# A change to a kernel

A Trainium2 kernel in raw Bass. Each change is traced through the code before it is run; then its result is given, and at the end why.

## The inputs

From the reference program:

~~~python
kernel_name = 'mk_prb_d2_jaxref_r8_c2f5c0'
~~~

The reference program's inputs, by name, type and shape:

~~~text
L0_attn_x: float32 [4, 512, 256]
L0_attn_wq: float32 [256, 256]
L0_attn_bq: float32 [256]
L0_attn_wk: float32 [256, 256]
L0_attn_bk: float32 [256]
L0_attn_wv: float32 [256, 256]
L0_attn_bv: float32 [256]
L0_attn_wo: float32 [256, 256]
L0_attn_bo: float32 [256]
L0_ffn_router_weight: float32 [32, 256]
L0_ffn_e_bias: float32 [32]
L0_ffn_Wg: float32 [32, 176, 256]
L0_ffn_Wu: float32 [32, 176, 256]
L0_ffn_Wd: float32 [32, 256, 176]
L0_ffn_sWg: float32 [352, 256]
L0_ffn_sWu: float32 [352, 256]
L0_ffn_sWd: float32 [256, 352]
L1_attn_Wq: float32 [16, 256]
L1_attn_Wk: float32 [16, 256]
L1_attn_Wog: float32 [256, 256]
L1_attn_Wig: float32 [256, 256]
L1_attn_g_weight: float32 [256]
L1_ffn_gate_weight: float32 [8, 256]
L1_ffn_gate_w: float32 [8, 176, 256]
L1_ffn_up_w: float32 [8, 176, 256]
L1_ffn_down_w: float32 [8, 256, 176]
L1_ffn_sh_gate_w: float32 [352, 256]
L1_ffn_sh_up_w: float32 [352, 256]
L1_ffn_sh_down_w: float32 [256, 352]
~~~

## The kernel

This version passes the check below. Parts that the changes do not touch are left out, as marked.

~~~python
from contextlib import ExitStack
import numpy as np
import concourse.bass as bass
from concourse import mybir
F32 = mybir.dt.float32
F32R = mybir.dt.float32r
ALU = mybir.AluOpType
ACT = mybir.ActivationFunctionType
AX_X = mybir.AxisListType.X
P = 128
D = 256
KD = D // P
BATCH, SEQ = 4, 512
T = BATCH * SEQ
BLK = 512
NBLK = T // BLK
NT = T // P
HEAD = 16
LN_EPS = 1e-5
E0, G0, F0 = 32, 8, 176
# ... lines 21 to 26 left out
KC0, KC1 = 2 * E0 + 1, 2 * E1 + 1
# ... lines 28 to 30 left out
C_ID, C_HEADS, C_CAUSAL, C_START, C_TRI = 0, P, 2 * P, 3 * P, 3 * P + SEQ
C_ALL = C_TRI + G0 * G0 + G1 * G1 + E1 * E1 + 2
C_EPS, C_TINY = C_ALL - 2, C_ALL - 1
C_HSEL = C_ALL
C_ALL += 2 * (D // HEAD)
TINY = 1e-8
V_BQ, V_BO, V_GW, V_ROUTE0 = 0, 2, 4, 6
# ... lines 38 to 49 stand in the diff
ROUTE_AT = LOGITS_AT + 1
# ... lines 51 to 57 stand in the diff
SW = D + D // HEAD
R_BKV, R_EB = 0, 2 * D
R_ALL = R_EB + E0
class Phase:
    def __init__(self, layer, half, first):
        self.layer, self.half, self.first = layer, half, first
        self.tiles = (TILES0, TILES1)[layer]
        self.kc = (KC0, KC1)[layer]
        self.pairs = (self.tiles - 1) // 2
        self.rest = self.tiles - 2 * self.pairs
        self.peel = {0: COMB0_AT // 4 + 1, 1: HALF_DONE // 4 + 1}.get(2 * layer + half, self.pairs)
        self.last = first + self.tiles
PHASES = []
# ... lines 71 to 76 left out
    half = int(ph.layer == 1)
# ... lines 78 to 80 left out
def build(nc, x_t, x_nat, w_attn, vecs, rows, consts, w_gla, moe0, moe1, expand0, expand1, out_t):
    with ExitStack() as ctx:
# ... lines 83 to 86 left out
        def f(ap):
            return ap.bitcast(F32)
        banks = ctx.enter_context(nc.psum_tensor("banks", [P, 8, BLK], F32))
        bank = [banks[:, i, :] for i in range(8)]
        x = sb("x", [P, KD, T])
        xn = sb("xn", [P, KD, T])
        xn_hi = sb("xn_hi", [P, KD, T], F32R)
        xn_lo = sb("xn_lo", [P, KD, T], F32R)
        square = sb("square", [P, 2, KD, BLK])
        std = sb("std", [P, 2, BLK])
        x_tok = x[:].rearrange("p k (c j d) -> p (k c) j d", c=2, d=D)
        turned = square[:].rearrange("p a k n -> p (a k n)").rearrange("p (q j d) -> p q j d", j=2, d=D)
        bn = sb("bn", [P, NT, 6])
        mean_var = sb("mean_var", [P, NT, 2])
        rstd = sb("rstd", [P, NT])
        cst = sb("cst", [P, C_ALL])
# ... lines 103 to 110 left out
        w_raw = sb("w_raw", [P, 2, 3 * D])
# ... lines 112 to 115 left out
        e_raw = sb("e_raw", [P, 2, P])
# ... lines 117 to 171 left out
        const_made = sem("const_made")
        raw_in = [sem(f"raw_in{b}") for b in range(2)]
        x_t_in = sem("x_t_in")
        token_tp = sem("token_tp")
        var_done = sem("var_done")
        std_done = sem("std_done")
        nat_normed = sem("nat_normed")
        norm_tp = sem("norm_tp")
        normed = sem("normed")
        norm_hi = sem("norm_hi")
        norm_lo = sem("norm_lo")
# ... lines 183 to 185 left out
        score_done = sem("score_done")
        comb_done = sem("comb_done")
        comb_tp = sem("comb_tp")
        comb_t_done = sem("comb_t_done")
# ... lines 190 to 197 left out
        q_biased = sem("q_biased")
# ... lines 199 to 204 left out
        state_masked = sem("state_masked")
# ... lines 206 to 208 left out
        attn_nat = sem("attn_nat")
# ... lines 210 to 213 left out
        attn_done = sem("attn_done")
# ... lines 215 to 217 left out
        gu_lo_done = sem("gu_lo_done")
        dn_hi_done = sem("dn_hi_done")
        dn_lo_done = sem("dn_lo_done")
# ... lines 221 to 223 left out
        down_mm = sem("down_mm")
# ... lines 225 to 229 left out
        acc_read = sem("acc_read")
# ... lines 231 to 234 left out
        tokens_out = sem("tokens_out")
# ... lines 236 to 263 left out
        def blk(c):
            return slice(c * BLK, (c + 1) * BLK)
        @block.sync
        def _(sp):
            def tokens_in(c):
                sp.dma_start(x_tok[:, c], x_nat[blk(c), :].rearrange("(j p) d -> p j d", p=P))\
                    .then_inc(x_in[c], 16)
            tokens_in(0)
            sp.dma_start(cst[:], consts).then_inc(const_in, 16)
            tokens_in(1)
            sp.dma_start(vec[:], vecs).then_inc(const_in, 16)
            sp.dma_start(row[:], rows.partition_broadcast(P)).then_inc(const_in, 16)
# ... lines 276 to 287 stand in the diff
                    sp.dma_start(w1_raw[:], w_gla).then_inc(small_in, 16)
                for m in range(2):
                    n = ph.first + m
                    if n >= 2:
# ... lines 292 to 308 stand in the diff
                    sp.wait_ge(gu_lo_done, n - 1)
                    load_tile(ph, n, ph.tiles - 1)
            for half in range(2):
                for a in range(4):
                    kd, c = a // 2, 2 * half + a % 2
                    sp.wait_ge(acc_read, 8 + 4 * half + a + 1)
                    if half == 0:
                        sp.wait_ge(y_added, c + 1)
                    sp.dma_start(out_t[:, kd, blk(c)], x[:, kd, blk(c)]).then_inc(stored, 16)
            sp.wait_ge(stored, 16 * 8)
        @block.gpsimd
        def _(pool):
            nc.gpsimd.memset(mean_w[:], 1.0 / D)
            nc.gpsimd.memset(ones[:], 1.0)
            nc.gpsimd.memset(state[:], 0.0).then_inc(const_made, 1)
            nc.gpsimd.memset(f(kv_hi[:, :, 2 * D:2 * D + 2]), 1.0).then_inc(const_made, 1)
            nc.gpsimd.memset(f(kv_lo[:, :, 2 * D:2 * D + 2]), 0.0).then_inc(const_made, 1)
            nc.gpsimd.memset(f(zero[:]), 0.0).then_inc(const_made, 1)
# ... lines 327 to 330 left out
            for n, (hi, lo, raw) in enumerate(parts):
                nc.gpsimd.tensor_copy(hi, raw).then_inc(small_hi_done, 1)
                pool.wait_ge(small_hi_done, n + 1)
                nc.gpsimd.tensor_tensor(lo, raw, f(hi), ALU.subtract).then_inc(small_lo_done, 1)
# ... lines 335 to 338 left out
            def attention_parts(b):
                if b >= 1:
                    pool.wait_ge(state_mm, 2 * b)
                for t in range(4 * b, 4 * b + 4):
                    pool.wait_ge(kv_biased, t + 1)
                    v = (slice(None), t % 4, slice(D, 2 * D))
                    split(kv_hi[v], kv_lo[v], kv[v], value_hi_done, t + 1)
                k = (slice(None), slice(None), slice(0, D))
                pool.wait_ge(kv_full, b + 1)
                split(kv_hi[k], kv_lo[k], kv[k], kv_hi_done, b + 1).then_inc(kv_lo_done, 1)
                pool.wait_ge(q_full, b + 1)
# ... lines 350 to 355 stand in the diff
                pool.wait_ge(attn_hi_done, b + 1)
                nc.gpsimd.tensor_tensor(a_lo[:, :, b % 2, :], xn[:, :, blk(b)], f(a_hi[:, :, b % 2, :]),
                                        ALU.subtract).then_inc(attn_lo_done, 1)
            for b in range(BATCH):
                attention_parts(b)
                if b >= 1:
                    output_low(b - 1)
# ... lines 363 to 369 stand in the diff
                    pool.wait_ge(norm_hi, n)
                    nc.gpsimd.tensor_tensor(xn_lo[:, :, cols], xn[:, :, cols], f(xn_hi[:, :, cols]),
                                            ALU.subtract).then_inc(norm_lo, 1)
            pool.wait_ge(attn_nat, NT)
            for z in (q_bd[:], k_bd[:], e_bd[:], f(kq_hi[:]), f(kq_lo[:])):
                last = nc.gpsimd.memset(z, 0.0)
            last.then_inc(pool_chain, 1)
            norm_parts(0)
# ... lines 378 to 386 left out
            pool.wait_ge(pool_chain, 2 + BATCH)
            for b in range(BATCH):
                own = (slice(None), slice(None), slice(None), b, slice(32 * b, 32 * b + HEAD))
                nc.gpsimd.tensor_tensor(kq_lo[own], raw, f(kq_hi[own]), ALU.subtract).then_inc(small_lo_done, 1)
# ... lines 391 to 403 left out
            for c in range(NBLK + 1):
                if c < NBLK:
# ... lines 406 to 408 left out
                    nc.gpsimd.tensor_tensor(a_lo[:, :, c % 2, :], xn[:, :, blk(c)], f(a_hi[:, :, c % 2, :]),
                                            ALU.subtract).then_inc(o_lo_done, 1)
# ... lines 411 to 415 left out
        def _(pe):
# ... lines 417 to 420 left out
                return pe.matmul(out, wl[wsl], mh[msl], start=False, stop=stop, skip_group_check=True)
            XN = (xn_hi, xn_lo)
            W0, WO = (w0_hi, w0_lo), (wo_hi, wo_lo)
            KQ, OG = (kq_hi, kq_lo), (og_hi, og_lo)
# ... lines 425 to 432 stand in the diff
                                          x_tok[:, c, j, k * P:(k + 1) * P], cst[:, C_ID:C_ID + P])
                mm.then_inc(norm_tp, 1)
            def logits(tiles, to, n_e, v0):
                for t in tiles:
                    at = t % 8 * n_e
                    for k in range(KD):
                        mm = pe.matmul(to[:, at:at + P], xn[:, k, t * P:(t + 1) * P],
                                       vec[:, v0 + k * P:v0 + (k + 1) * P], start=k == 0, stop=k == 1)
# ... lines 441 to 474 stand in the diff
                mm.then_inc(kv_mm, 1)
            def query_product(b, m):
                if m == 0:
                    pe.wait_ge(kv_biased, 4 * b + 4)
                else:
                    pe.wait_ge(q_biased, 2 * b + 1)
                for k in range(KD):
                    mm = three(side, W0, (everything, k, slice(m * P, m * P + P)),
                               XN, (everything, k, blk(b)), k == 0, k == 1)
                mm.then_inc(q_mm, 1)
            def state_product(b, hb):
                pe.wait_ge(kv_lo_done, b + 1)
# ... lines 487 to 495 stand in the diff
                mm.then_inc(state_mm, 1)
            def ratio_product(t):
                b, j = t // 4, t % 4
                pe.wait_ge(state_lo_done, b + 1)
                pe.wait_ge(q_lo_done, b + 1)
                if j:
                    pe.wait_ge(attn_nat, t)
# ... lines 503 to 509 stand in the diff
                mm.then_inc(ratio_mm, 1)
            def attn_turn(b, k):
# ... lines 512 to 519 stand in the diff
                mm.then_inc(attn_tp, 1)
            def out_product(b, m, start):
                pe.wait_ge(attn_lo_done, b + 1)
                for k in range(KD):
                    mm = three(bank[4 + 2 * m + b % 2][:], WO, (everything, k, slice(m * P, m * P + P)),
                               (a_hi, a_lo), (everything, k, b % 2, everything), start and k == 0, False)
                mm.then_inc(projected, 1)
            def step0(n, end):
                b, m = n // FRAME, n % FRAME
                if b < BATCH and m < QUERY_AT:
# ... lines 530 to 535 stand in the diff
                    state_product(b, end)
                elif b >= 1 and m == TURN_AT:
                    attn_turn(b - 1, end)
                elif 2 <= b < BATCH and m == OUT_PARTS_AT:
                    out_product(b - 2, end, False)
                elif n == COMB0_AT:
                    pe.wait_ge(comb_done, 2)
                    if end == 0:
                        pe.wait_ge(attn_done, 2 * BATCH)
                    else:
                        pe.wait_ge(comb_t_done, 3)
                    combine_turn(2 + end, KC0, side)
            def turn_tokens(half, q):
                if q == 0:
                    pe.wait_ge(acc_read, 4 * (half + 1))
                    if half == 1:
                        pe.wait_ge(comb_t_done, NBLK + 2)
                else:
                    pe.wait_ge(tokens_out, QUARTERS * half + q)
                for j in range(2):
                    t = 8 * half + 2 * q + j
                    for k in range(KD):
                        mm = pe.transpose(side[:, j * D + k * P:j * D + (k + 1) * P],
# ... lines 559 to 565 stand in the diff
                else:
                    pe.wait_ge(normed, n)
                for k in range(KD):
                    for j in range(2):
                        mm = pe.transpose(side[:, (2 * k + j) * P:(2 * k + j + 1) * P],
# ... lines 571 to 577 stand in the diff
                else:
                    pe.wait_ge(gla_act, 1)
                for b in range(BATCH):
                    for k in range(KD):
                        mm = three(side[:], KQ, (everything, k, w, b, everything),
                                   XN, (everything, k, blk(b)), b == 0 and k == 0, b == 3 and k == 1)
                mm.then_inc(gla_kq_mm, 1)
            def combine1(half, s):
                c = 2 * half + s
                pe.wait_ge(comb_done, 3 + half)
                if s == 1:
                    pe.wait_ge(comb_t_done, NBLK + c)
# ... lines 590 to 592 left out
            def chunk_front(i):
                pe.wait_ge(chunk_in, i + 1)
                if i == 0:
                    pe.wait_ge(gla_ready, 1)
                    pe.wait_ge(comb_t_done, 2 * NBLK)
# ... lines 598 to 603 left out
                pe.transpose(side[:, D:D + P], e_bd[:, i].rearrange("p b s -> p (b s)"),
                             cst[:, C_ID:C_ID + P]).then_inc(v_tp, 1)
                pe.matmul(side[:, D + P:D + 2 * P], k_bd[:, i].rearrange("p b s -> p (b s)"),
                          q_bd[:, i].rearrange("p b s -> p (b s)"), start=True, stop=True).then_inc(sc_mm, 1)
            def chunk_back(i):
# ... lines 609 to 614 left out
                for m in range(KD):
# ... lines 616 to 618 left out
                    mm = pe.matmul(o, s_st[:, i % 2, m * P:(m + 1) * P],
                                   q_bd[:, i].rearrange("p b s -> p (b s)"), start=False, stop=True,
                                   skip_group_check=True)
                mm.then_inc(o_mm, 1)
            def mean_square(c):
# ... lines 624 to 626 left out
                for t in range(4 * c, 4 * c + 4):
                    j = t % 4
                    for k in range(KD):
                        mm = pe.matmul(side[:, t:t + P], square[:, c % 2, k, j * P:(j + 1) * P],
                                       mean_w[:], start=k == 0, stop=k == 1)
                mm.then_inc(ms_mm, 1)
# ... lines 633 to 639 left out
            def gate_product(c, m):
# ... lines 641 to 645 left out
                for k in range(KD):
                    three(side[:], OG, (everything, k, slice(D + m * P, D + m * P + P)),
                          XN, (everything, k, blk(c)), k == 0, False)
                for k in range(KD):
                    mm = three(side[:], OG, (everything, k, slice(m * P, m * P + P)),
# ... lines 651 to 662 stand in the diff
                elif half == 1 and KQ_AT <= n < KQ_AT + 2:
                    recurrence_product(n - KQ_AT)
                elif half == 1 and CHUNKS_AT <= n < MEAN_AT:
                    chunk_front(n - CHUNKS_AT)
                elif half == 1 and MEAN_AT <= n < OUT_AT:
                    mean_square(n - MEAN_AT)
                elif half == 1 and OUT_AT <= n < OUT_AT + 3 * NBLK:
# ... lines 670 to 677 left out
            def unit_front(ph, i, tb, ub, beside=False):
                par, s, u, tile = tb % 2, ub % 2, 4 * i + ub, 2 * i + tb
                toks = blk(2 * ph.half + s)
                pe.wait_ge(gu_lo_done, tile + 1)
                if needed(u):
                    pe.wait_ge(weighted, u)
                pe.matmul(bank[2][:], e_sel[0:ph.kc, par, :], comb_t[0:ph.kc, toks],
                          start=True, stop=True).then_inc(cw_mm, 1)
                if needed(u):
                    pe.wait_ge(silu_done, u)
                for k in range(KD):
                    mm = three(bank[0][:], (w_gu_hi, w_gu_lo), (everything, par, slice(k * P, k * P + P)),
                               XN, (everything, k, toks), k == 0, k == 1)
                mm.then_inc(gate_mm, 1)
                if beside:
                    step(ph, ub, 0)
                if needed(u):
                    pe.wait_ge(hid_done, u)
                for k in range(KD):
                    mm = three(bank[1][:], (w_gu_hi, w_gu_lo), (everything, par, slice(D + k * P, D + k * P + P)),
                               XN, (everything, k, toks), k == 0, k == 1)
                mm.then_inc(up_mm, 1)
            def unit_down(ph, i, tb, ub, last=False):
                par, s, u, tile = tb % 2, ub % 2, 4 * i + ub, 2 * i + tb
                pe.wait_ge(dn_lo_done, tile + 1)
                pe.wait_ge(h_lo_done, u + 1)
                for m in range(KD):
                    mm = three(bank[4 + 2 * m + s][:], (w_dn_hi, w_dn_lo), (everything, par, slice(m * P, m * P + P)),
                               (h_hi, h_lo), (everything, s, everything), False, last)
                mm.then_inc(down_mm, 1)
            def step(ph, u, end):
                n = aside(ph, u)
                if ph is PHASES[0]:
                    step0(u, end)
                elif end == 0:
# ... lines 713 to 715 left out
            def experts(ph, begin):
                t0 = ph.first
                def two_tiles(i, tb, ub, beside=False):
                    for j in range(4):
                        unit_front(ph, i, tb + (j + 1) // 2, ub + j + 1, beside)
# ... lines 721 to 727 stand in the diff
                    two_tiles(0, t0 + 2 * i, 2 * t0 + 4 * i, True)
                if ph.peel < ph.pairs:
                    with pe.Fori(ph.peel, ph.pairs) as i:
                        two_tiles(i, t0, 2 * t0)
                beside = ph.layer == 1
# ... lines 733 to 743 stand in the diff
            def begin_half1():
                for m in range(KD):
                    for s in range(2):
                        pe.wait_ge(acc_read, 2 * m + s + 1)
                        out_product(2 + s, m, True)
# ... lines 749 to 768 stand in the diff
            def norm_std(c):
                act.wait_ge(var_done, c + 1)
                nc.scalar.activation(rstd[:, 4 * c:4 * c + 4], mean_var[:, 4 * c:4 * c + 4, 1], ACT.Sqrt,
                                     bias=cst[:, C_EPS:C_EPS + 1]).then_inc(std_done, 1)
            def norm_parts(c):
                act.wait_ge(norm_tp, c + 1)
                nc.scalar.copy(xn[:, :, blk(c)], banks[:, 4 + 2 * (c % 2):6 + 2 * (c % 2), :]).then_inc(normed, 1)
                act.wait_ge(normed, c + 1)
                nc.scalar.copy(xn_hi[:, :, blk(c)], xn[:, :, blk(c)]).then_inc(norm_hi, 1)
# ... lines 778 to 799 stand in the diff
                act.wait_ge(q_min, 2 * b + 2)
                nc.scalar.activation(q_exp, q_exp, ACT.Exp).then_inc(q_exped, 1)
            def attn_evac(b, k):
                act.wait_ge(attn_tp, 2 * b + k + 1)
                nc.scalar.copy(xn[:, k, blk(b)], side).then_inc(attn_done, 1)
            def attn_high(b):
                act.wait_ge(attn_done, 2 * b + 2)
                if b >= 2:
                    act.wait_ge(projected, 2 * (b - 1))
# ... lines 809 to 814 stand in the diff
                    attn_evac(b - 1, end)
                if n == COMB0_AT:
                    comb_copy(2 + end, 2 + end, KC0, side)
                if b >= 1 and m == OUT_PARTS_AT and end == 1:
                    attn_high(b - 1)
            def chunk_act(i):
# ... lines 821 to 823 left out
                nc.scalar.copy(v_nat[:, i % 2, :], side[:, 0:D])
                nc.scalar.copy(ke[:, i % 2, :], side[:, D:D + P]).then_inc(v_done, 1)
            def o_out(i):
                act.wait_ge(o_mm, i + 1)
                act.wait_ge(s_done, i + 1)
                for m in range(KD):
                    cp = nc.scalar.copy(
                        xn[:, m, :].rearrange("p (b c s) -> p c b s", b=BATCH, s=CH)[:, i],
                        side[:, D + m * P:D + (m + 1) * P].rearrange("p (b s) -> p b s", b=BATCH))
                cp.then_inc(o_done, 1)
            def o_square(c):
# ... lines 835 to 837 left out
                nc.scalar.activation(square[:, c % 2], xn[:, :, blk(c)], ACT.Square).then_inc(osq_done, 1)
            def o_high(c):
                if c >= 2:
                    act.wait_ge(go_mm, 2 * (c - 1))
                nc.scalar.copy(a_hi[:, :, c % 2, :], xn[:, :, blk(c)]).then_inc(o_hi_done, 1)
# ... lines 843 to 848 stand in the diff
                    nc.scalar.copy(turned[:, q], side.rearrange("p (j d) -> p j d", d=D)).then_inc(tokens_out, 1)
                elif n == STD_AT:
                    act.wait_ge(var_done, NBLK + half + 1)
                    nc.scalar.activation(rstd[:, tiles], mean_var[:, tiles, 1], ACT.Sqrt, bias=eps)\
# ... lines 853 to 859 stand in the diff
                    if half == 1:
                        act.wait_ge(gla_kq_mm, 1)
                        nc.scalar.activation(rec_q[:], side[:], ACT.Silu).then_inc(gla_act, 1)
                    act.wait_ge(score_done, 3 + half)
                    nc.scalar.activation(pick[:, tiles, 0:E1], score[:, tiles, 0:E1], ACT.Exp)\
                        .then_inc(softmax_exp, 1)
                elif COMB_AT <= n < HALF_DONE:
                    c = 2 * half + n - COMB_AT
                    comb_copy(c, NBLK + c, KC1, side)
                elif half == 1 and n == KQ_AT + 1:
                    act.wait_ge(gla_kq_mm, 2)
                    nc.scalar.activation(rec_k[:], side[:], ACT.Sigmoid).then_inc(gla_act, 1)
                    act.wait_ge(gla_act, 2)
                    nc.scalar.activation(std[:, 0, :], rec_k[:], ACT.Sigmoid, scale=-1.0).then_inc(gla_act, 1)
                elif half == 1 and CHUNKS_AT <= n < MEAN_AT:
                    chunk_act(n - CHUNKS_AT)
                elif half == 1 and n == OUT_AT - 1:
                    act.wait_ge(ms_mm, NBLK)
                    nc.scalar.activation(rstd[:], side[:, 0:NT], ACT.Sqrt, bias=eps).then_inc(rms_std, 1)
# ... lines 879 to 902 left out
            def split_gu(ph, i, tb):
                par = tb % 2
                act.wait_ge(raw_in[par], 32 * i + 32 * (tb // 2 + 1))
                if needed(4 * i + 2 * tb - 2):
                    act.wait_ge(up_mm, 4 * i + (2 * tb - 2))
                nc.scalar.copy(e_sel[0:ph.kc, par, :], e_raw[0:ph.kc, par, :]).then_inc(gu_hi_done, 1)
                nc.scalar.copy(w_gu_hi[:, par, :], w_raw[:, par, 0:2 * D]).then_inc(gu_hi_done, 1)
            def split_dn(i, tb):
# ... lines 911 to 913 left out
                nc.scalar.copy(w_dn_hi[:, par, :], w_raw[:, par, 2 * D:3 * D]).then_inc(dn_hi_done, 1)
            def unit(ph, ph_next, i, tb, ub, beside=False):
# ... lines 916 to 919 left out
                nc.scalar.activation(gate[:, s, :], bank[0][:], ACT.Silu).then_inc(silu_done, 1)
# ... lines 921 to 930 left out
                nc.scalar.copy(h_hi[:, s, :], gate[:, s, :]).then_inc(h_hi_done, 1)
                if beside:
                    step(ph, ub, 1)
            def experts(ph):
                t0 = ph.first
# ... lines 936 to 954 left out
        def _(dve):
            links = [0]
            def link(ins):
                links[0] += 1
                ins.then_inc(chain, 1)
                dve.wait_ge(chain, links[0])
# ... lines 961 to 963 left out
            def stats(tiles, tokens):
                for n, t in enumerate(tiles):
                    last = v.bn_stats(bn[:, t, :], tokens(n))
                link(last)
                for t in tiles:
                    last = v.bn_aggr(mean_var[:, t, :], bn[:, t, :])
                return last
            def normalise(tiles, tokens):
                for n, t in enumerate(tiles):
                    last = v.tensor_scalar(tokens(n), tokens(n), mean_var[:, t, 0:1], rstd[:, t:t + 1],
                                           ALU.subtract, ALU.mult)
                last.then_inc(nat_normed, 1)
            def norm_stats(c):
                dve.wait_ge(x_in[c], 16)
                stats(range(4 * c, 4 * c + 4), lambda j: x_tok[:, c, j, :]).then_inc(var_done, 1)
            def norm_apply(c):
                dve.wait_ge(std_done, c + 1)
                link(v.reciprocal(rstd[:, 4 * c:4 * c + 4], rstd[:, 4 * c:4 * c + 4]))
                normalise(range(4 * c, 4 * c + 4), lambda j: x_tok[:, c, j, :])
# ... lines 983 to 995 stand in the diff
                                ALU.subtract).then_inc(norm_lo, 1)
            def wide(nt, n):
                return tuple(c[:, 0:nt * n * n].rearrange("p (t a b) -> p t a b", t=nt, a=n) for c in compare)
# ... lines 999 to 1012 left out
            def combine_parts(tiles, w, n_e):
                link(v.tensor_copy(comb[:, tiles, 0:n_e].bitcast(F32R), w))
                v.tensor_tensor(comb[:, tiles, n_e:2 * n_e], w, comb[:, tiles, 0:n_e], ALU.subtract)
                v.memset(comb[:, tiles, 2 * n_e:2 * n_e + 1], 1.0).then_inc(comb_done, 1)
            def route0(half, piece):
                nt = NT // 2
                tiles = slice(nt * half, nt * half + nt)
                sc, pk, rp, gr, total = (t[:, tiles] for t in (score, pick, rep, group, tot))
                group_order = (gr, nt, G0, cst[:, C_TRI:C_TRI + G0 * G0])
                if piece == 0:
                    dve.wait_ge(score_done, half + 1)
# ... lines 1024 to 1076 left out
            def query_bias(b, m):
# ... lines 1078 to 1081 left out
                v.tensor_scalar(qf[:, m, :], side, vec[:, V_BQ + m:V_BQ + m + 1], None, ALU.add).then_inc(q_biased, 1)
                dve.wait_ge(q_biased, u + 1)
# ... lines 1084 to 1087 left out
            def mask_state(u):
# ... lines 1089 to 1095 left out
                v.tensor_scalar(state[:, hb, D:SW], cst[:, own:own + D // HEAD], side[:, D:D + 1], None,
                                ALU.mult).then_inc(state_masked, 1)
            def ratio(t):
# ... lines 1099 to 1104 left out
                v.tensor_tensor(a_nat[:, t % 4].rearrange("p (h e) -> p h e", h=nh),
                                side[:, 0:D].rearrange("p (h e) -> p h e", h=nh),
                                inv[:].unsqueeze(2).to_broadcast([P, nh, HEAD]), ALU.mult).then_inc(attn_nat, 1)
            def step0(n, end):
                b, m = n // FRAME, n % FRAME
                if b < BATCH and m < QUERY_AT:
                    kv_bias(4 * b + 2 * (m - KV_AT) + end)
                if b < BATCH and m == QUERY_AT:
                    query_bias(b, end)
                if b >= 1 and RATIO_AT <= m < RATIO_AT + 2:
                    ratio(4 * (b - 1) + 2 * (m - RATIO_AT) + end)
                if b < BATCH and m == EXP_AT and end == 1:
                    dve.wait_ge(kv_exped, b + 1)
                    elu_plus_one(kv[:, :, 0:D], kv_exp).then_inc(kv_full, 1)
                if b < BATCH and m == EXP_AT + 1 and end == 1:
                    dve.wait_ge(q_exped, b + 1)
# ... lines 1121 to 1126 stand in the diff
                nt = NT // 2
                tiles = slice(nt * half, nt * half + nt)
                w8, ex, total = score[:, tiles, 0:E1], pick[:, tiles, 0:E1], tot[:, tiles]
                two = ex.rearrange("p t (g e) -> p t g e", g=G1)
                gr, masked, sel = group[:, tiles, 0:G1], rep[:, tiles, 0:E1], rep[:, tiles, E1:2 * E1]
                t1 = C_TRI + G0 * G0
                group_order = (gr, nt, G1, cst[:, t1:t1 + G1 * G1])
                expert_order = (masked, nt, E1, cst[:, t1 + G1 * G1:t1 + G1 * G1 + E1 * E1])
                if n == LOGITS_AT:
                    dve.wait_ge(logits_done, NBLK + half + 1)
                    link(v.tensor_copy(w8, side[:, 0:nt * E1].rearrange("p (t e) -> p t e", e=E1)))
                    link(v.tensor_reduce(total[:, :, 0], w8, AX_X, ALU.max))
                    v.tensor_tensor(w8, w8, total.to_broadcast([P, nt, E1]), ALU.subtract).then_inc(score_done, 1)
# ... lines 1140 to 1160 left out
            def decays(part):
                decay, first = std[:, 0, :], std[:, 1, :]
# ... lines 1163 to 1207 left out
            def diagonal(c):
                if c >= 2:
                    dve.wait_ge(spread_mm, c - 1)
                for j in range(4):
                    last = v.tensor_scalar(std[:, c % 2, j * P:(j + 1) * P], cst[:, C_ID:C_ID + P],
                                           rstd[:, 4 * c + j:4 * c + j + 1], None, ALU.mult)
                last.then_inc(diag_done, 1)
            def output(c, part):
# ... lines 1216 to 1224 left out
                last = v.scalar_tensor_tensor(out=xn[:, m, blk(c)], in0=xn[:, m, blk(c)],
                                              scalar=vec[:, V_GW + m:V_GW + m + 1], in1=og_gate[:, m, :],
                                              op0=ALU.mult, op1=ALU.mult)
                if m == 1:
                    last.then_inc(y_done, 1)
            def step1(half, n):
# ... lines 1231 to 1240 stand in the diff
                    if n == STD_AT:
                        dve.wait_ge(std_done, NBLK + half + 1)
                        own = rstd[:, 8 * half:8 * half + 8]
                        link(v.reciprocal(own, own))
                    for q in range(2 * (n - STD_AT), 2 * (n - STD_AT) + 2):
                        t = 8 * half + 2 * q
                        normalise(range(t, t + 2), lambda j: turned[:, q, j, :])
# ... lines 1248 to 1272 left out
            def split_gu(i, tb):
# ... lines 1274 to 1277 left out
                v.tensor_tensor(w_gu_lo[:, par, :], w_raw[:, par, 0:2 * D], f(w_gu_hi[:, par, :]),
                                ALU.subtract).then_inc(gu_lo_done, 1)
            def split_dn(i, tb):
# ... lines 1281 to 1284 left out
                v.tensor_tensor(w_dn_lo[:, par, :], w_raw[:, par, 2 * D:3 * D], f(w_dn_hi[:, par, :]),
                                ALU.subtract).then_inc(dn_lo_done, 1)
            def unit(split, i, tb, ub, ph=None):
# ... lines 1288 to 1290 left out
                v.tensor_tensor(gate[:, s, :], gate[:, s, :], bank[2][:], ALU.mult).then_inc(weighted, 1)
# ... lines 1292 to 1295 left out
                v.tensor_tensor(gate[:, s, :], gate[:, s, :], bank[1][:], ALU.mult).then_inc(hid_done, 1)
# ... lines 1297 to 1307 left out
            def experts(ph):
                t0 = ph.first
# ... lines 1310 to 1397 left out
        "moe0": _feature_tiles(TILES0, *(a[f"L0_ffn_{n}"] for n in ("Wg", "Wu", "Wd", "sWg", "sWu", "sWd"))),
        "moe1": _feature_tiles(TILES1, *(a[f"L1_ffn_{n}"] for n in ("gate_w", "up_w", "down_w", "sh_gate_w",
                                                                  "sh_up_w", "sh_down_w"))),
# ... lines 1401 to 1413 left out
~~~

## The check

Each version is built for the chip and then run in the instruction-level simulator with its race detector on. The run must end, and the outputs must be finite and agree with the reference within bounds. A version can fail by a data race, a semaphore race, a deadlock, NaN or inf, wrong values, a read of memory that it has not written, or a refusal by the build. The simulator fills memory that was never written with NaN and refuses most reads of bytes that still belong to an earlier tile.

## Change 1, to the kernel above

~~~diff
--- before.py
+++ after.py
@@ -38,12 +38,14 @@
 V_ROUTE1 = V_ROUTE0 + KD * P
 V_ALL = V_ROUTE1 + KD * P
 FRAME = 8
-KV_AT, QUERY_AT, EXP_AT, STATE_AT = 0, 2, 3, 5
-RATIO_AT, TURN_AT, OUT_PARTS_AT = 3, 6, 7
+KV_AT, QUERY_AT, EXP_AT, STATE_AT = 0, 2, 3, 6
+RATIO_AT, TURN_AT, OUT_PARTS_AT = 3, 5, 7
 ROUTE0_AT = (7, 15, 23, 31, 32, 33, 34)
 COMB0_AT = BATCH * FRAME + FRAME - 1
+WIDTH0_AT, LOGITS0_AT = RATIO_AT, TURN_AT
+NORMS0 = 2 + 4
 QUARTERS = 4
-TOKENS_AT = 0
+TOKENS_AT = 1
 STD_AT = TOKENS_AT + QUARTERS
 WIDTH_AT = STD_AT + 1
 LOGITS_AT = WIDTH_AT + QUARTERS
@@ -51,7 +53,7 @@
 COMB_AT = ROUTE_AT + 6
 HALF_DONE = COMB_AT + 2
 KQ_AT = ROUTE_AT
-DECAY_AT = COMB_AT
+DECAY_AT = COMB_AT - 1
 CHUNKS_AT = DECAY_AT + 6
 MEAN_AT = CHUNKS_AT + SEQ // 32
 OUT_AT = MEAN_AT + NBLK
@@ -276,12 +278,22 @@
             for c in range(2, NBLK):
                 tokens_in(c)
             sp.dma_start(w0_raw[:], w_attn).then_inc(small_in, 16)
-            sp.wait_ge(norm_tp, NBLK)
-            sp.dma_start(x[:], x_t).then_inc(x_t_in, 16)
             def load_tile(ph, n, m):
                 src, sel = ((moe0, expand0), (moe1, expand1))[ph.layer]
                 sp.dma_start(w_raw[:, n % 2, :], src[m]).then_inc(raw_in[n % 2], 16)
                 sp.dma_start(e_raw[0:ph.kc, n % 2, :], sel[m]).then_inc(raw_in[n % 2], 16)
+            def load_pairs(ph, first, last):
+                with sp.Fori(first, last) as i:
+                    for j in range(2):
+                        n = ph.first + 2 + j
+                        sp.wait_ge(dn_lo_done, 2 * i + (n - 1))
+                        sp.wait_ge(gu_lo_done, 2 * i + (n - 1))
+                        src, sel = ((moe0, expand0), (moe1, expand1))[ph.layer]
+                        b = n % 2
+                        sp.dma_start(w_raw[:, b, :], src[bass.ds(2 * i + (2 + j), 1), :, :]
+                                     .rearrange("a p n -> p (a n)")).then_inc(raw_in[b], 16)
+                        sp.dma_start(e_raw[0:ph.kc, b, :], sel[bass.ds(2 * i + (2 + j), 1), :, :]
+                                     .rearrange("a p n -> p (a n)")).then_inc(raw_in[b], 16)
             for ph in PHASES:
                 if ph.layer == 1 and ph.half == 0:
                     sp.wait_ge(attn_nat, NT)
@@ -292,17 +304,14 @@
                         sp.wait_ge(dn_lo_done, n - 1)
                         sp.wait_ge(gu_lo_done, n - 1)
                     load_tile(ph, n, m)
-                with sp.Fori(0, (ph.tiles - 2) // 2) as i:
-                    for j in range(2):
-                        n = ph.first + 2 + j
-                        sp.wait_ge(dn_lo_done, 2 * i + (n - 1))
-                        sp.wait_ge(gu_lo_done, 2 * i + (n - 1))
-                        src, sel = ((moe0, expand0), (moe1, expand1))[ph.layer]
-                        b = n % 2
-                        sp.dma_start(w_raw[:, b, :], src[bass.ds(2 * i + (2 + j), 1), :, :]
-                                     .rearrange("a p n -> p (a n)")).then_inc(raw_in[b], 16)
-                        sp.dma_start(e_raw[0:ph.kc, b, :], sel[bass.ds(2 * i + (2 + j), 1), :, :]
-                                     .rearrange("a p n -> p (a n)")).then_inc(raw_in[b], 16)
+                pairs = (ph.tiles - 2) // 2
+                if ph is PHASES[0]:
+                    load_pairs(ph, 0, FRAME)
+                    sp.wait_ge(norm_tp, NORMS0)
+                    sp.dma_start(x[:], x_t).then_inc(x_t_in, 16)
+                    load_pairs(ph, FRAME, pairs)
+                else:
+                    load_pairs(ph, 0, pairs)
                 if ph.tiles % 2:
                     n = ph.last - 1
                     sp.wait_ge(dn_lo_done, n - 1)
@@ -350,6 +359,12 @@
                 if b >= 1:
                     pool.wait_ge(ratio_mm, 4 * b)
                 split(q_hi[:], q_lo[:], qf[:], q_hi_done, b + 1).then_inc(q_lo_done, 1)
+                if b == 0:
+                    for q in range(QUARTERS):
+                        cols = slice((8 + 2 * q) * P, (8 + 2 * q + 2) * P)
+                        pool.wait_ge(norm_hi, 2 + q + 1)
+                        nc.gpsimd.tensor_tensor(xn_lo[:, :, cols], xn[:, :, cols], f(xn_hi[:, :, cols]),
+                                                ALU.subtract).then_inc(norm_lo, 1)
                 pool.wait_ge(state_masked, 2 * b + 2)
                 split(state_hi[:], state_lo[:], state[:], state_hi_done, b + 1).then_inc(state_lo_done, 1)
             def output_low(b):
@@ -363,7 +378,7 @@
             output_low(BATCH - 1)
             def norm_parts(half):
                 for q in range(QUARTERS):
-                    n = NBLK + QUARTERS * half + q + 1
+                    n = NORMS0 + QUARTERS * half + q + 1
                     cols = slice((8 * half + 2 * q) * P, (8 * half + 2 * q + 2) * P)
                     pool.wait_ge(normed, n)
                     nc.gpsimd.tensor_copy(xn_hi[:, :, cols], xn[:, :, cols]).then_inc(norm_hi, 1)
@@ -425,8 +440,6 @@
             everything = slice(None)
             def to_width(c):
                 pe.wait_ge(nat_normed, c + 1)
-                if c >= 2:
-                    pe.wait_ge(normed, c - 1)
                 for k in range(KD):
                     for j in range(4):
                         mm = pe.transpose(bank[4 + 2 * (c % 2) + k][:, j * P:(j + 1) * P],
@@ -441,34 +454,40 @@
                 mm.then_inc(logits_done, 1)
             def logits0(c):
                 pe.wait_ge(normed, c + 1)
-                logits(range(4 * c, 4 * c + 4), bank[2 + c // 2], E0, V_ROUTE0)
+                logits(range(4 * c, 4 * c + 4), bank[2], E0, V_ROUTE0)
             def combine_turn(c, kc, to):
                 for j in range(4):
                     mm = pe.transpose(to[0:kc, j * P:(j + 1) * P], comb[:, 4 * c + j, 0:kc], cst[:, C_ID:C_ID + P])
                 mm.then_inc(comb_tp, 1)
             pe.wait_ge(const_in, 48)
-            for c in range(NBLK):
+            for c in range(2):
                 to_width(c)
-                if c >= 1:
-                    logits0(c - 1)
-            logits0(NBLK - 1)
+            for c in range(2):
+                logits0(c)
             pe.wait_ge(comb_done, 1)
             for c in range(2):
                 combine_turn(c, KC0, bank[c])
             side = bank[3]
+            def turn_width0(q):
+                pe.wait_ge(nat_normed, 2 + q + 1)
+                if q == 0:
+                    pe.wait_ge(q_biased, 2)
+                else:
+                    pe.wait_ge(norm_hi, 2 + q)
+                for k in range(KD):
+                    for j in range(2):
+                        t = 8 + 2 * q + j
+                        mm = pe.transpose(side[:, (2 * k + j) * P:(2 * k + j + 1) * P],
+                                          x_tok[:, t // 4, t % 4, k * P:(k + 1) * P], cst[:, C_ID:C_ID + P])
+                mm.then_inc(norm_tp, 1)
             def kv_product(t):
                 b = t // 4
-                pe.wait_ge(norm_lo, b + 1)
+                pe.wait_ge(norm_lo, b + 1 if b < 2 else NORMS0)
                 pe.wait_ge(small_lo_done, 3)
-                if t == 0:
-                    pe.wait_ge(score_done, 2)
-                    pe.wait_ge(const_made, 4)
-                elif t % 4:
+                if t % 4:
                     pe.wait_ge(kv_biased, t)
-                elif b == 1:
-                    pe.wait_ge(state_masked, 2)
-                else:
-                    pe.wait_ge(attn_done, 2 * (b - 1))
+                elif b >= 1:
+                    pe.wait_ge(state_masked, 2 * b)
                 for k in range(KD):
                     mm = three(side, XN, (everything, k, slice(t * P, t * P + P)),
                                W0, (everything, k, slice(D, 3 * D)), k == 0, k == 1)
@@ -487,9 +506,10 @@
                 if hb == 1:
                     pe.wait_ge(state_masked, 2 * b + 1)
                 elif b == 0:
-                    pe.wait_ge(q_biased, 2)
-                else:
-                    pe.wait_ge(attn_nat, 4 * b)
+                    pe.wait_ge(const_made, 4)
+                    pe.wait_ge(score_done, 2)
+                else:
+                    pe.wait_ge(attn_done, 2 * b)
                 for j in range(4):
                     mm = three(side[:, 0:D + 2], (kv_hi, kv_lo), (everything, j, slice(hb * P, hb * P + P)),
                                (kv_hi, kv_lo), (everything, j, slice(D, 2 * D + 2)), j == 0, j == 3)
@@ -503,7 +523,7 @@
                 elif b + 1 < BATCH:
                     pe.wait_ge(q_biased, 2 * (b + 1) + 2)
                 else:
-                    pe.wait_ge(attn_done, 2 * b)
+                    pe.wait_ge(state_masked, 2 * BATCH)
                 for hb in range(2):
                     mm = three(side[:, 0:SW], (q_hi, q_lo), (everything, hb, slice(j * P, j * P + P)),
                                (state_hi, state_lo), (everything, hb, everything), hb == 0, hb == 1)
@@ -512,8 +532,6 @@
                 pe.wait_ge(attn_nat, 4 * b + 4)
                 if k == 1:
                     pe.wait_ge(attn_done, 2 * b + 1)
-                elif b + 1 < BATCH:
-                    pe.wait_ge(state_masked, 2 * (b + 1) + 2)
                 for j in range(4):
                     mm = pe.transpose(side[:, j * P:(j + 1) * P], a_nat[:, j, k * P:(k + 1) * P],
                                       cst[:, C_ID:C_ID + P])
@@ -530,6 +548,11 @@
                     kv_product(4 * b + 2 * (m - KV_AT) + end)
                 elif b < BATCH and m == QUERY_AT:
                     query_product(b, end)
+                elif b == 0 and WIDTH0_AT <= m < WIDTH0_AT + 2:
+                    turn_width0(2 * (m - WIDTH0_AT) + end)
+                elif b == 0 and m == LOGITS0_AT:
+                    pe.wait_ge(normed, NORMS0)
+                    logits(range(8 + 4 * end, 12 + 4 * end), side, E0, V_ROUTE0)
                 elif b >= 1 and RATIO_AT <= m < RATIO_AT + 2:
                     ratio_product(4 * (b - 1) + 2 * (m - RATIO_AT) + end)
                 elif b < BATCH and m == STATE_AT:
@@ -559,7 +582,7 @@
                                           x[:, k, t * P:(t + 1) * P], cst[:, C_ID:C_ID + P])
                 mm.then_inc(token_tp, 1)
             def turn_width(half, q):
-                n = NBLK + QUARTERS * half + q
+                n = NORMS0 + QUARTERS * half + q
                 pe.wait_ge(nat_normed, n + 1)
                 if q == 0:
                     pe.wait_ge(tokens_out, QUARTERS * (half + 1))
@@ -571,7 +594,7 @@
                                           turned[:, q, j, k * P:(k + 1) * P], cst[:, C_ID:C_ID + P])
                 mm.then_inc(norm_tp, 1)
             def recurrence_product(w):
-                pe.wait_ge(norm_lo, NBLK + 2 * QUARTERS)
+                pe.wait_ge(norm_lo, NORMS0 + 2 * QUARTERS)
                 pe.wait_ge(small_lo_done, 4 + BATCH)
                 if w == 0:
                     pe.wait_ge(score_done, 4)
@@ -651,12 +674,12 @@
                                (a_hi, a_lo), (everything, k, c % 2, everything), False, k == 1)
                 mm.then_inc(go_mm, 1)
             def step1(half, n):
-                if n < STD_AT:
+                if TOKENS_AT <= n < STD_AT:
                     turn_tokens(half, n - TOKENS_AT)
                 elif WIDTH_AT <= n < LOGITS_AT:
                     turn_width(half, n - WIDTH_AT)
                 elif n == LOGITS_AT:
-                    pe.wait_ge(normed, NBLK + QUARTERS * (half + 1))
+                    pe.wait_ge(normed, NORMS0 + QUARTERS * (half + 1))
                     logits(range(8 * half, 8 * half + 8), side, E1, V_ROUTE1)
                 elif COMB_AT <= n < HALF_DONE:
                     combine1(half, n - COMB_AT)
@@ -721,7 +744,6 @@
                         unit_down(ph, i, tb + j // 2, ub + j)
                         if beside:
                             step(ph, ub + j + 1, 1)
-                unit_front(ph, 0, t0, 2 * t0, True)
                 begin()
                 step(ph, 2 * t0, 1)
                 for i in range(ph.peel):
@@ -733,11 +755,21 @@
                 for u in range(2 * (t0 + 2 * ph.pairs), 2 * ph.last):
                     if u + 1 < 2 * ph.last:
                         unit_front(ph, 0, (u + 1) // 2, u + 1, beside)
+                    elif ph is not PHASES[-1]:
+                        first_front(PHASES[PHASES.index(ph) + 1])
                     unit_down(ph, 0, u // 2, u, last=u // 2 == ph.last - 1)
                     if beside and u + 1 < 2 * ph.last:
                         step(ph, u + 1, 1)
+            def first_front(ph):
+                if ph.layer == 0:
+                    pe.wait_ge(norm_lo, (2, NORMS0)[ph.half])
+                else:
+                    pe.wait_ge(norm_lo, NORMS0 + QUARTERS * (ph.half + 1))
+                pe.wait_ge(comb_t_done, NBLK * ph.layer + 2 * ph.half + 2)
+                unit_front(ph, 0, ph.first, 2 * ph.first, True)
             def begin_half0():
                 pe.wait_ge(const_made, 4)
+                pe.wait_ge(normed, 2)
                 for a in range(4):
                     pe.matmul(bank[4 + a][:], zero[:], xn_hi[:, 0, blk(0)], start=True, stop=False,
                               skip_group_check=True)
@@ -749,20 +781,14 @@
             def begin1(half):
                 def go():
                     for a in range(4):
-                        if half == 1:
-                            pe.wait_ge(acc_read, 8 + a + 1)
+                        pe.wait_ge(acc_read, 4 * (1 + half) + a + 1)
                         pe.matmul(bank[4 + a][:], zero[:], xn_hi[:, 0, blk(0)], start=True, stop=False,
                                   skip_group_check=True)
                 return go
-            pe.wait_ge(norm_lo, 2)
-            pe.wait_ge(comb_t_done, 2)
-            pe.wait_ge(normed, NBLK)
+            first_front(PHASES[0])
             experts(PHASES[0], begin_half0)
-            pe.wait_ge(comb_t_done, NBLK)
             experts(PHASES[1], begin_half1)
             for half in range(2):
-                pe.wait_ge(norm_lo, NBLK + QUARTERS * (half + 1))
-                pe.wait_ge(comb_t_done, NBLK + 2 * (half + 1))
                 experts(PHASES[2 + half], begin1(half))
         @block.scalar
         def _(act):
@@ -778,22 +804,30 @@
             def norm():
                 norm_std(0)
                 norm_std(1)
-                for c in range(NBLK):
-                    norm_parts(c)
-                    if c + 2 < NBLK:
-                        norm_std(c + 2)
+                norm_parts(0)
+                norm_parts(1)
+                norm_std(2)
+                norm_std(3)
             act.wait_ge(const_in, 48)
             norm()
-            for half in range(2):
+            def scores(half, source):
                 act.wait_ge(logits_done, 2 * half + 2)
                 nc.scalar.activation(score[:, 8 * half:8 * half + 8].rearrange("p t e -> p (t e)"),
-                                     bank[2 + half][:, 0:8 * E0], ACT.Sigmoid).then_inc(score_done, 1)
+                                     source[:, 0:8 * E0], ACT.Sigmoid).then_inc(score_done, 1)
+            scores(0, bank[2])
             def comb_copy(c, n, kc, source):
                 act.wait_ge(comb_tp, n + 1)
                 nc.scalar.copy(comb_t[0:kc, blk(c)], source[0:kc, :]).then_inc(comb_t_done, 1)
             for c in range(2):
                 comb_copy(c, c, KC0, bank[c])
             side = bank[3]
+            def norm_quarter(q):
+                n = 2 + q + 1
+                cols = slice((8 + 2 * q) * P, (8 + 2 * q + 2) * P)
+                act.wait_ge(norm_tp, n)
+                nc.scalar.copy(xn[:, :, cols], side.rearrange("p (k n) -> p k n", k=KD)).then_inc(normed, 1)
+                act.wait_ge(normed, n)
+                nc.scalar.copy(xn_hi[:, :, cols], xn[:, :, cols]).then_inc(norm_hi, 1)
             def exponentials(b):
                 act.wait_ge(kv_min, 4 * b + 4)
                 nc.scalar.activation(kv_exp, kv_exp, ACT.Exp).then_inc(kv_exped, 1)
@@ -809,6 +843,10 @@
                 nc.scalar.copy(a_hi[:, :, b % 2, :], xn[:, :, blk(b)]).then_inc(attn_hi_done, 1)
             def step0(n, end):
                 b, m = n // FRAME, n % FRAME
+                if b == 0 and WIDTH0_AT <= m < WIDTH0_AT + 2:
+                    norm_quarter(2 * (m - WIDTH0_AT) + end)
+                if b == 0 and m == LOGITS0_AT and end == 1:
+                    scores(1, side)
                 if b < BATCH and m == EXP_AT and end == 0:
                     exponentials(b)
                 if b >= 1 and m == TURN_AT:
@@ -843,6 +881,8 @@
             def step1(half, n):
                 eps = cst[:, C_EPS:C_EPS + 1]
                 tiles = slice(8 * half, 8 * half + 8)
+                if n < TOKENS_AT:
+                    return
                 if n < STD_AT:
                     q = n - TOKENS_AT
                     act.wait_ge(token_tp, QUARTERS * half + q + 1)
@@ -853,7 +893,7 @@
                         .then_inc(std_done, 1)
                 elif n < LOGITS_AT:
                     q = n - WIDTH_AT
-                    act.wait_ge(norm_tp, NBLK + QUARTERS * half + q + 1)
+                    act.wait_ge(norm_tp, NORMS0 + QUARTERS * half + q + 1)
                     nc.scalar.copy(xn[:, :, (8 * half + 2 * q) * P:(8 * half + 2 * q + 2) * P],
                                    side.rearrange("p (k n) -> p k n", k=KD)).then_inc(normed, 1)
                 elif n == ROUTE_AT:
@@ -983,13 +1023,17 @@
             def norm():
                 norm_stats(0)
                 norm_stats(1)
-                for c in range(NBLK):
-                    norm_apply(c)
-                    if c >= 1:
-                        norm_low(c - 1)
-                    if c + 2 < NBLK:
-                        norm_stats(c + 2)
-                norm_low(NBLK - 1)
+                norm_apply(0)
+                norm_apply(1)
+                norm_stats(2)
+                norm_low(0)
+                norm_stats(3)
+                norm_low(1)
+                dve.wait_ge(std_done, NBLK)
+                link(v.reciprocal(rstd[:, 8:NT], rstd[:, 8:NT]))
+            def norm_quarter(q):
+                t = 8 + 2 * q
+                normalise(range(t, t + 2), lambda j: x_tok[:, (t + j) // 4, (t + j) % 4, :])
             def norm_low(c):
                 dve.wait_ge(norm_hi, c + 1)
                 v.tensor_tensor(xn_lo[:, :, blk(c)], xn[:, :, blk(c)], f(xn_hi[:, :, blk(c)]),
@@ -1121,6 +1165,9 @@
                     elu_plus_one(qf[:], q_exp).then_inc(q_full, 1)
                 if b < BATCH and m == STATE_AT:
                     mask_state(2 * b + end)
+                if 1 <= n <= 2 and end == 1:
+                    norm_quarter(2 * n - 2)
+                    norm_quarter(2 * n - 1)
                 if n in ROUTE0_AT and end == 1:
                     route0(1, ROUTE0_AT.index(n))
             def route1(half, n):
@@ -1231,10 +1278,11 @@
                 if half == 1 and CHUNKS_AT <= n < MEAN_AT:
                     chunk_scores(n - CHUNKS_AT)
             def step1_end(half, n):
-                if n < STD_AT:
-                    t = 8 * half + 2 * n
-                    dve.wait_ge(tokens_out, QUARTERS * half + n + 1)
-                    last = stats(range(t, t + 2), lambda j: turned[:, n, j, :])
+                if TOKENS_AT <= n < STD_AT:
+                    q = n - TOKENS_AT
+                    t = 8 * half + 2 * q
+                    dve.wait_ge(tokens_out, QUARTERS * half + q + 1)
+                    last = stats(range(t, t + 2), lambda j: turned[:, q, j, :])
                     if n == STD_AT - 1:
                         last.then_inc(var_done, 1)
                 if STD_AT <= n < STD_AT + 2:
~~~

### Trace

1. Hunks in order.
 - Constants: STATE_AT 5→6, TURN_AT 6→5, TOKENS_AT 0→1, DECAY_AT one lower relative to COMB_AT; NORMS0 = 6.
 - SP: `load_pairs`; the load of `x` moves behind eight pairs of phase 0.
 - Pool: four quarters of `xn_lo` inside `attention_parts(0)`; renumbered `norm_parts`.
 - PE preamble: two `to_width`, two `logits0` in bank 2; new `turn_width0` in bank 3 (`side`); waits of kv, state, ratio and turn; `step0` branches; `turn_width`, `recurrence_product` and `step1` numbers; `first_front` before the previous phase's last `unit_down`; `begin` functions.
 - ACT: `norm`, `scores`, `norm_quarter`, `step0`, `step1`.
 - DVE: `norm`, `norm_quarter`, `step0`, `step1_end`.

2. Preamble, DVE against ACT. DVE runs stats 0 and 1, apply 0 (std_done 1), apply 1 (2), stats 2, low 0 (norm_hi 1), stats 3, low 1, then `dve.wait_ge(std_done, NBLK)`. ACT runs std 0 and 1, parts 0 and 1, then std 2 (var_done 3) and std 3 (var_done 4). Can low 0 block stats 2, which ACT needs? Low 0 needs only norm_parts(0), before ACT's std 2, and PE's `to_width(0)` needs only nat_normed 1. No cycle. The reciprocal of `rstd[:, 8:NT]` follows both square roots and is linked before `norm_quarter`.

3. Counts. nat_normed: applies give 1, 2; quarters give 3..6. `turn_width0(q)` waits 3+q, giving norm_tp 3..6; ACT waits `norm_tp, n` with n = 3..6 and gives normed and norm_hi 3..6. Pool gives norm_lo 3..6 after DVE's 1, 2. Could pool's third increment overtake DVE's second? Pool needs norm_hi 3, hence nat_normed 3, which DVE increments after `norm_low(1)`; the Trainium skill makes the Vector queue strict FIFO, and the engine-attached update fires on completion. Later numbers: `turn_width(0,0)` has n = 6, waits nat_normed 7, and ACT waits norm_tp 7. Pool `norm_parts(0)` starts at 7. Recurrence waits 14 = 6+8. var_done and std_done remain four before layer 1, so `NBLK + half + 1` still fits.

4. Indices of the quarter. For q=0, t=8 reads `x_tok[:, 2, 0]` and `[:, 2, 1]`; q=3, t=14 reads `[:, 3, 2]`, `[:, 3, 3]`. PE places (k,j) at columns (2k+j)*128, and ACT's `"p (k n) -> p k n"` with n=256 matches. `xn` columns are 1024+256q. The lambda's `t` is the one of `norm_quarter`, not the loop variable in `normalise`. Correct.

5. `x` overwritten by `x_t`. Can the DMA meet readers of `x_tok`? `sp.wait_ge(norm_tp, NORMS0)` requires the last transpose, which waits nat_normed 6; bn_stats comes earlier on DVE. SP first passes i=0..7; the last trip waits dn_lo_done 14+2=16, about unit 30. norm_tp 6 arrives at step 4, so this does not block. Pair 8 then continues; peel is 39//4+1 = 10 pairs, and phase 0 with F0=176 and 32 experts has at least 44 tiles, so pairs exceeds 8. The first readers of the reloaded `x` wait behind x_t_in in left-out lines, at the end of the phase.

6. Bank 3, frame 0. kv(0) has no side wait: the preamble now uses banks 4-7, 2, 0 and 1, so side is untouched. kv t waits kv_biased t. Query 0 waits kv_biased 4, query 1 q_biased 1. `turn_width0(0)` waits q_biased 2; q=1..3 wait norm_hi 3, 4, 5, after ACT's copy. Logits wait normed 6. Columns reach 7*32+128 = 352. `scores(1, side)` waits logits_done 4. State(0,0) waits score_done 2, then state(0,1) state_masked 1. Closed throughout.

7. Frame 1 and a later frame. kv(4) waits `state_masked, 2 * b` = 2. Query follows. Ratio(0) waits q_biased 4, later ratios attn_nat. Turn k=0 waits attn_nat 4, k=1 attn_done 1. State(1,0) waits attn_done 2. kv(8) waits state_masked 4. In frame 4, ratio(12) waits state_masked 8 and the turn waits attn_nat 16; comb at n=39 waits attn_done 8. Each names the latest user of side.

8. Does the swap of turn and state make a cycle with Pool? For b=1 Pool waits state_mm 2, kv_biased, q_full 2, ratio_mm 4 (steps 11, 12), state_masked 4 (step 14), then attn_hi_done 1 at step 15. Ratio(0) needs state_lo_done 1 and q_lo_done 1, both from `attention_parts(0)`. No cycle. In b=0 the quarters follow q_full (step 4) and need norm_hi at steps 3, 4. kv(8) at step 16 needs norm_lo 6, which does not depend on the state split. The quarters precede `pool.wait_ge(state_masked, 2)`.

9. `xn` overwritten by attention. `attn_evac` touches blk(2) only in frame 3; kv(8) needs norm_lo 6, so Pool has read those columns, and logits read them at n=5. kv b=2 and 3 read hi and lo after norm_lo 6, which implies norm_hi 6.

10. Removed const_made 4 before kv(0): kv does not read the memset columns. State(0,0) and `begin_half0` wait it. The latter also waits normed 2, freeing banks 4-7; xn_hi blk(0) is covered by norm_lo 2 in `first_front`.

11. `first_front` of phase 1 precedes the last `unit_down`. It waits norm_lo 6, comb_t_done 4, then the unit waits weighted/silu/hid of the previous unit. Its banks 0-2 differ from accumulators 4-7. Does its step wait on acc_read, which needs the last down? n=0 is now idle: `if TOKENS_AT <= n < STD_AT`. Turn_tokens comes at n=1, after begin. That shift prevents the deadlock. Phase 2 waits norm_lo 10 and comb_t_done 6, phase 3 norm_lo 14 and comb_t_done 8. `begin1(0)` now waits acc_read 5..8, needed since step 0 no longer does; `begin1(1)` keeps 9..12.

12. Does gu_lo_done for the next phase's first tile come before DVE's accumulator read? Deciding lines of DVE `experts` are left out. ACT's `unit(ph, ph_next, ...)` carries the next phase, which suggests the split occurs inside the last unit. SP's load of that tile has no accumulator wait. Not closable from print, no failure shown.

13. Layer 1 step numbers: STD 5, WIDTH 6, LOGITS 10, ROUTE 11, COMB 17, HALF_DONE 19, DECAY 16, CHUNKS 22, as before for the last two. Peel of phase 1 is 19//4+1 = 5, unchanged. Decay's first part now shares n=16 with the last routing step on DVE; the inputs come at KQ_AT+1 = 12. Scratch used by `decays` is left out. ACT returns for n<1, and DVE's `q = n - TOKENS_AT` picks slots 0..3 with tiles 8*half+2q. Good.

14. Weighing: all printed counts and bank hand-overs close. The riskiest access is the early front of a following phase before the last down product; it closes for side and accumulators by the idle step at n=0 and `acc_read` in `begin1`, with the unseen DVE split order as remaining doubt (a deadlock if wrong). Second is the decay step at n=16. The forecast is a pass.

Verdict before the run: it passes the check (chance of passing: 77 in 100).

### Result

The version passed the check.

## Why change 1 passed

A near version failed with a data race:

~~~text
PsumBankConflict: PSUM bank conflict (core 0): DVE READ(banks) and the earlier PE WRITE(banks) both use PSUM bank 4, partitions 0-31, and nothing orders them: the earlier instruction is PE instruction #4142 and engine DVE is only synchronized with PE instructions through #4141.
Prior Instruction I-3185 :  PE Matmult out=[dt.float32@banks_set+2048:[[4096, 128], [1, 512]]] in=[dt.float32r@xn_hi_set:[[4096, 128], [1, 512]], dt.float32r@zero_set:[[128, 128], [1, 128]]] start_tensor_calc=True stop_tensor_calc=False tile_size=(128, 128) tile_position=(0, 0) 
[cut]
~~~

From that version to this one:

~~~diff
--- before.py
+++ after.py
@@ -782,6 +782,5 @@
                 def go():
                     for a in range(4):
-                        if half == 1:
-                            pe.wait_ge(acc_read, 8 + a + 1)
+                        pe.wait_ge(acc_read, 4 * (1 + half) + a + 1)
                         pe.matmul(bank[4 + a][:], zero[:], xn_hi[:, 0, blk(0)], start=True, stop=False,
                                   skip_group_check=True)
~~~

The easiest place to break is the opening of bank 4 for `PHASES[2]`. `begin1(0)` issues a `start=True` matmul of `zero` into `bank[4 + a][:]`. DVE must already have read the previous phase's sums there.

In the earlier passing kernel the guard was indirect. `PHASES[2]` ran step 0 inside its first `unit_front`, and with `TOKENS_AT = 0` that step was `turn_tokens(1, 0)`, which waits `acc_read` for 4 * (half + 1) = 8. The change sets `TOKENS_AT = 1`, so step 0 does nothing. It also moves that front ahead of the last `unit_down`, where a wait for 8 could not be met. The guard must therefore stand in `begin1`: `pe.wait_ge(acc_read, 4 * (1 + half) + a + 1)` gives 5..8 for half 0 and 9..12 for half 1.

The near version kept `if half == 1:`. Its message pairs a DVE read of bank 4 with PE instruction #4142, a start matmul of `zero_set` and `xn_hi_set`, while DVE is synchronized only through #4141. The phase is not named; the half-0 opening is likely, since only its wait differs.

The rule comes from the message and the PSUM page: two engines on one bank and the same partitions need an order. The page adds that the chip raises a collision error and does not arbitrate.

The trace in hindsight. Step 11 decided it: `begin1(0)` "now waits acc_read 5..8, needed since step 0 no longer does". Recounted, that holds: the old wait was `acc_read` 8 in `turn_tokens(1, 0)`, and the near run shows the race without the new one.

Step 2 asks "Can low 0 block stats 2", but the code puts `norm_stats(2)` before `norm_low(0)`; what low 0 can hold back is `norm_stats(3)`. The absence of a cycle stands, since `norm_parts(0)` precedes `norm_std(2)` on ACT.

Step 12 (split order in DVE `experts`) and the `decays` scratch in step 13 rested on left-out lines. The pass settles both for the simulator only. That an idle step 0 averts a deadlock is reasoned from the code; not run.

To carry over. When a side step that waits on `acc_read` is moved later, or a unit front is hoisted over the previous phase's last `unit_down`, check that the accumulator-opening matmul itself waits for the reads of its bank, with the count of the right phase.
